# A change to a kernel

A Trainium2 kernel in raw Bass. Each change is traced through the code before it is run; then its result is given, and at the end why.

## The inputs

From the reference program:

~~~python
kernel_name = 'mk_metaformer_d1_conv_nhwc256_r2_9c6d52'
~~~

The reference program's inputs, by name, type and shape:

~~~text
x: float32 [1, 256, 64, 128]
L0_conv_protein_pair: float32 [1, 256, 256, 64]
L0_conv_compound_pair: float32 [1, 64, 64, 64]
L0_conv_z_mask: float32 [1, 256, 64, 1]
L0_conv_ln_w: float32 [128]
L0_conv_ln_b: float32 [128]
L0_conv_lnc_w: float32 [64]
L0_conv_lnc_b: float32 [64]
L0_conv_gate_w: float32 [128, 64]
L0_conv_gate_b: float32 [64]
L0_conv_lin_w: float32 [128, 64]
L0_conv_lin_b: float32 [64]
L0_conv_eg_w: float32 [128, 128]
L0_conv_eg_b: float32 [128]
L0_conv_as_w: float32 [64, 128]
L0_conv_as_b: float32 [128]
L0_ffn_Wr: float32 [128, 8]
L0_ffn_br: float32 [8]
L0_ffn_ln_g: float32 [8, 128]
L0_ffn_ln_b: float32 [8, 128]
L0_ffn_W1: float32 [8, 128, 512]
L0_ffn_b1: float32 [8, 512]
L0_ffn_W2: float32 [8, 512, 128]
L0_ffn_b2: float32 [8, 128]
~~~

## The kernel

This version passes the check below. Parts that the changes do not touch are left out, as marked.

~~~python
import numpy as np
import concourse.bass as bass
from concourse import mybir
from contextlib import ExitStack
f32 = mybir.dt.float32
bf16 = mybir.dt.bfloat16
ALU = mybir.AluOpType
ACT = mybir.ActivationFunctionType
AX = mybir.AxisListType
P = 128
NP, NC, E, C = 256, 64, 128, 64
IC = NP // P
TG = 4
GROUPS = IC * NC // TG
GH = GROUPS // IC
# ... lines 16 to 18 left out
NE, D, H = 8, 128, 512
HC = H // P
NL = NE - 1
NG = 2 * NL
N = NP * NC
RB = 2
TR = RB * P
CAP = N + TR
# ... lines 27 to 29 left out
ROWS = NL * CAP + TR
SCALE = 16.0
ROW = D + 8
# ... lines 33 to 43 stand in the diff
u32 = mybir.dt.uint32
def pipeline(eng, count, unroll, stages, depth=2, before=None, after=None):
    longest = max(max(lag) if isinstance(lag, tuple) else lag for lag, _ in stages)
    peel = -(-(longest + depth) // unroll)
    def step(n, u, top):
        for lag, stage in stages:
            if isinstance(lag, tuple):
                at_work = [not isinstance(n, int) or 0 <= n - l < top for l in lag]
                if any(at_work):
                    stage(n, u, at_work)
                continue
            if isinstance(n, int) and not 0 <= n - lag < top:
                continue
            stage(n - lag, (u - lag) % unroll)
    for n in range(peel * unroll):
        if before and n % unroll == 0:
            before(n)
        step(n, n % unroll, count)
    if after:
        assert after[0] >= count - 1
    with eng.Fori(peel, count // unroll) as t:
        if before:
            before(t * unroll)
        for u in range(unroll):
            step(t * unroll + u, u, count)
    if after and after[0] == count - 1:
        after[1]()
    for n in range(count, count + longest):
        if before and n % unroll == 0:
            before(n)
        step(n, n % unroll, count)
        if after and after[0] == n:
            after[1]()
def wait_reuse(eng, sem, n, depth, base=0):
    if isinstance(n, int) and n < depth:
        if base:
            eng.wait_ge(sem, base)
        return
    eng.wait_ge(sem, n + (base - depth + 1))
def two_lists(eng, stages, before=None):
# ... lines 84 to 103 left out
def build(nc, x, pp, cp, z_mask, ln_w, ln_b, lnc_w, lnc_b, gate_w, gate_b, lin_w, lin_b, eg_w, eg_b,
          as_w, as_b, Wr, br, ffn_g, ffn_b, W1, b1, W2, b2, out, g_dram, row_dram, row2_dram):
    with ExitStack() as ctx:
        def sb(name, shape, dt=f32):
            return ctx.enter_context(nc.sbuf_tensor(name, shape, dt))
# ... lines 109 to 112 left out
        AB = ABz[:, NC:NC + IC * C * NC].rearrange("p (h c j) -> p h c j", h=IC, c=C)
        ABT = sb("ABT", [P, C // 2, P])
        CPz = sb("CPz", [P, C, NC])
        B = sb("B", [P, NC, C])
        CPraw = B
# ... lines 118 to 140 stand in the diff
        xnm, xvv, xrs, xsh = (work[:, a:a + 64].rearrange("p (s t) -> p s t", s=4) for a in (5296, 5360, 5424, 5488))
        Mk = sb("Mk", [P, IC * NC])
        Wz = sb("Wz", [P, 2 * C + E])
        colv = sb("colv", [P, 8])
        asz = sb("asz", [P, 2, E])
        asr = AB[:, 0, 0:2, :].rearrange("p c j -> p (c j)")
        Wr_ident = sb("Wr_ident", [P, NE + P])
        Wrs = Wr_ident[:, 0:NE]
        ident = Wr_ident[:, NE:]
# ... lines 150 to 159 left out
        xk = ABTf[:, 0:2048].rearrange("p (s t e) -> p s t e", s=4, t=TG)
        L = work[:, 3072:3584].rearrange("p (j e) -> p j e", e=NE)
        M1, M2, S1, S2, DL, LT, PA, PB, PT, PID = range(10)
        idx = sb("idx", [P, NC], u32)
        tot = sb("tot", [P, NG], bf16)
        run = sb("run", [P, NG])
        IG = sb("IG", [P, NG])
# ... lines 167 to 171 left out
        tau = sb("tau", [P, 1])
        taui = work[:, 5608:5609].bitcast(i32)
        nti = work[:, 0:2 * NG].bitcast(i32).rearrange("p (v g) -> p v g", v=2)
# ... lines 175 to 186 stand in the diff
                self.oh = take(oh, NE * nj).rearrange("p (j e) -> p j e", e=NE)
                self.rank = take(rank, NG * nj).rearrange("p (g j) -> p g j", g=NG)
                self.ohp = take(ohp, NG * nj // 2).bitcast(bf16).rearrange("p (g j) -> p g j", g=NG)
# ... lines 190 to 195 stand in the diff
        W1s = flat[:, 8192:12288].rearrange("p (e h) -> p e h", e=NE)
        W2s = flat[:, 12288:16384].rearrange("p (e k d) -> p e k d", e=NE, k=HC)
        b1r = CPz[0:1, :, :].rearrange("p c j -> p (c j)")
        ABf = AB[:, :, :, :].rearrange("p h c j -> p (h c j)")
        b2s = ABf[0:1, 0:NE * D]
        b2p = ABf[0:1, 1024:2560].bitcast(bf16).rearrange("p (r n) -> p r n", r=3)
# ... lines 202 to 213 stand in the diff
        gbT = ABf[:, 3200:3216]
        Am = ABf[:, 3328:4352].rearrange("p (e m) -> p e m", e=NE)
        Hf = ABf[:, 0:2 * RB * H].rearrange("p (e q h) -> p e q h", e=2, q=2)
# ... lines 217 to 221 left out
        mean16 = ABf[0:1, 4352:4480]
        ps = [ctx.enter_context(nc.psum_tensor(f"ps{i}", [P, 512], f32)) for i in range(8)]
        S = {n: sem(n) for n in (
# ... lines 225 to 233 stand in the diff
        s = type("S", (), S)
        x_loaded = [sem(f"x_loaded{u}") for u in range(XS)]
        g_stored = [sem(f"g_stored{u}") for u in range(4)]
        g_loaded = [sem(f"g_loaded{u}") for u in range(4)]
        pp_loaded = [sem(f"pp_loaded{u}") for u in range(IC)]
        moved = [sem(f"moved{u}") for u in range(4)]
        scattered = sem("scattered")
        fw_loaded = sem("fw_loaded")
# ... lines 242 to 251 left out
        def _(sp):
# ... lines 253 to 257 left out
            def load_x(n, u):
# ... lines 259 to 265 left out
                if u % 4 == 0:
                    for q in range(2):
                        sp.dma_start(CPraw[q * C:(q + 1) * C, bass.ds(n * 2, 8), :],
                                     cpv[:, bass.ds(n * 2, 8), :]).then_inc(s.cp_loaded, 16)
            for n in range(GROUPS):
                load_x(n, n % XS)
            for h in range(IC):
                if h == 0:
                    for v in range(4):
                        sp.wait_ge(g_stored[v], 16 * (GROUPS // 4))
                else:
# ... lines 277 to 298 stand in the diff
                sp.dma_start(rows_of[NL * CAP:ROWS, :].rearrange("(p b) r -> p b r", b=RB), pad[:, :, 0:width]).then_inc(s.pads_out, 16)
            sp.wait_ge(s.cnt_done, 1)
            for v, (rows_of, width) in enumerate(lists):
                _, counts = nc.values_load_multi_w_load_instructions(nti[0:1, 1, v * NL:(v + 1) * NL], [mybir.EngineType.SP],
                                                                     min_val=0, max_val=N)
                for g in range(NL):
                    sp.dma_start(rows_of[bass.ds(counts[g] + g * CAP, TR), :].rearrange("(p b) r -> p b r", b=RB),
                                 pad[:, :, 0:width]).then_inc(s.pads_out, 16)
            sp.wait_ge(s.f_step, FSTEPS)
            for r in range(3):
                sp.dma_start(b2K[r:r + 1, :], b2p[:, r, :]).then_inc(s.b3f_dma, 16)
# ... lines 310 to 314 left out
            def load_tile(n, u, c, p):
# ... lines 316 to 321 left out
                rows_of, width = lists[p]
# ... lines 323 to 325 left out
        def _(pool):
# ... lines 327 to 337 left out
            pool.affine_select(out=ident[:, :], in_=ident[:, :], compare_op=ALU.not_equal, fill=1.0,
                               base=0, pattern=[[-1, P]], channel_multiplier=1).then_inc(s.p_setup, 1)
# ... lines 340 to 342 left out
            pool.affine_select(out=tri[:, :], in_=tri[:, :], compare_op=ALU.is_ge, fill=0.0,
                               base=-1, pattern=[[1, P]], channel_multiplier=-1).then_inc(s.p_setup, 1)
# ... lines 345 to 360 left out
            rs_x(0, 0)
            for n in range(GROUPS):
                if n % XB == 1 and n // XB + 1 < GROUPS // XB:
# ... lines 364 to 375 stand in the diff
                    if n >= 4:
                        pool.wait_ge(moved[n % 4], 16 * TG * (n // 4))
                    for j in range(TG * n, TG * (n + 1)):
                        pool.indirect_dma_start(row_dram, bass.IndirectOffsetOnAxis(ap=idx[:, j:j + 1], axis=0),
                                                rows[:, j, :], None).then_inc(moved[n % 4], 16)
                def set_keep(b):
                    pool.memset(choices[b].keep, 1.0).then_inc(s.keep_set, 1)
                    pool.wait_ge(s.keep_set, 2 * b + 1)
                    pool.memset(choices[b].keep[:, :, 0:1], 0.0).then_inc(s.keep_set, 1)
                def scatter(j0, j1):
                    for j in range(j0, j1):
# ... lines 387 to 394 stand in the diff
                        move_rows(g)
                    pool.wait_ge(s.blk_done, 2 * PAIRS)
                    set_keep(1)
                    set_keep(2)
# ... lines 399 to 413 stand in the diff
            last_row = pool.to_reg(ROWS - 1)
            def store_tile(n, u, c, p):
                pool.wait_ge(s.y_done, n + 1)
                pool.sem_inc(s.store_next, 1)
                for b in range(RB):
# ... lines 419 to 421 left out
                    else:
                        pool.indirect_dma_start(out_rows, bass.IndirectOffsetOnAxis(ap=Rw[:, u, b, TOK:TOK + 1].bitcast(u32), axis=0),
                                                Rw[:, u, b, 0:D], None, bounds_check=last_token, oob_is_err=False).then_inc(o_stored[u], 16)
# ... lines 425 to 428 left out
        def _(act):
            col = lambda a: a.rearrange("(p o) -> p o", o=1)
# ... lines 431 to 450 left out
            def norm_x(n, u):
# ... lines 452 to 455 left out
                for t in (2, 3):
                    c = u % XB * TG + t
                    i = act.activation(zh[:, u % 2, t, :], xr[:, u, t, :], ACT.Identity, bias=xsh[:, v, c:c + 1],
                                       scale=xrs[:, v, c:c + 1])
# ... lines 460 to 485 left out
            for h in range(IC):
                for m in range(C // 2 // 4):
                    act.wait_ge(s.abT_psum, h * 8 + m + 1)
# ... lines 489 to 495 stand in the diff
                                   ps[2 + m % 4][:, :].rearrange("p (c j) -> p c j", c=8), ACT.Copy).then_inc(s.blk_copied, 1)
                for q in range(PAIRS):
                    if q >= 4 or h:
                        act.wait_ge(s.blk_done, PAIRS * h + q - 3 if q >= 4 else PAIRS * h)
                    act.activation(ppc[:, q % 4, :, :, :], PPb[:, :, :].rearrange("p i (k c) -> p c k i", c=C)[:, 2 * q:2 * q + 2, :, :],
# ... lines 501 to 543 stand in the diff
                        a = act.activation(W2h[:, e, 0, :, :], W2s[:, e, :, :], ACT.Copy, scale=SCALE)
                    a.then_inc(s.w2_high, 1)
                    act.activation(mean16, meanw[0:1, :], ACT.Copy, scale=SCALE)
                    act.wait_ge(s.ft_setup, 1)
                    act.activation(gbT, ps[7][:, 0:2 * NE], ACT.Copy).then_inc(s.gb_kept, 1)
                    act.wait_ge(s.gb_kept, 1)
# ... lines 550 to 556 stand in the diff
            def xT_high(n, u, c, p):
                act.wait_ge(s.xT_psum, n + 1)
                act.activation(xTp[:, u % 5, 0, :], ps[u % 2][:, 0:TR], ACT.Copy).then_inc(s.xT_hi, 1)
# ... lines 560 to 572 left out
        def _(dve):
# ... lines 574 to 576 left out
            def stat_x(b):
                st, m = xstats, xmv
# ... lines 579 to 658 left out
            for q in range(2):
                lo, hi = q * C, (q + 1) * C
                dve.tensor_copy(CPz[lo:hi, q::2, :], CPraw[lo:hi, :, q::2].rearrange("k j c -> k c j")).then_inc(s.cp_done, 1)
            def choose(b):
                h, j0, j1 = BATCHES[b]
                nj, c = j1 - j0, choices[b]
                tails = [TAIL * b]
                def tail(i):
                    i.then_inc(s.tail, 1)
                    tails[0] += 1
                    dve.wait_ge(s.tail, tails[0])
# ... lines 670 to 680 stand in the diff
                    tail(dve.tensor_tensor(c.eqs, L[:, j0:j1, :], bc(c.m12[:, M1 + r, :]), ALU.is_equal))
                    tail(dve.tensor_tensor(c.eqs, c.eqs, k8, ALU.mult))
                    tail(dve.tensor_reduce(c.m12[:, S1 + r, :], c.eqs, AX.X, ALU.max))
# ... lines 684 to 695 left out
                for v, group in ((0, PT), (1, PID)):
                    i = dve.tensor_tensor(c.ohp[:, v * NL:(v + 1) * NL, :], c.m12[:, group, :].rearrange("p (o j) -> p o j", o=1).broadcast_to(lj),
                                          over(IG[:, v * NL:(v + 1) * NL], lj), ALU.is_equal)
# ... lines 699 to 711 stand in the diff
                dve.tensor_copy(rows[:, j0:j1, TOK:TOK + 1].rearrange("p j o -> p (j o)").bitcast(i32), tokid[:, h, j0:j1])
                dve.tensor_tensor(run[:, :], run[:, :], ps[7][:, 64:64 + NG], ALU.add)
                tail(dve.tensor_tensor(c.base, c.base, ps[7][:, 0:NG], ALU.add))
                if b == len(BATCHES) - 1:
                    dve.tensor_copy(nti[:, 1, :], run[:, :]).then_inc(s.cnt_done, 1)
# ... lines 717 to 720 left out
                if h:
                    for u in range(4):
                        dve.wait_ge(moved[u], 16 * NC // 4)
# ... lines 724 to 726 left out
                dve.wait_ge(s.w_given, b + 1)
                dve.tensor_scalar(rows[:, j0:j1, WLO:WHI + 1], rows[:, j0:j1, WLO:WHI + 1], 1.0 / SCALE, None, ALU.mult).then_inc(s.tail_done, 1)
# ... lines 729 to 801 stand in the diff
                i.then_inc(s.table, 1)
                steps[0] += 1
                dve.wait_ge(s.table, steps[0])
# ... lines 805 to 878 left out
        def _(pe):
# ... lines 880 to 898 left out
            def proj(n, u):
                pe.wait_ge(s.zT_copied, n + 1)
                wait_reuse(pe, s.ab_done, n, 2)
                for t in range(TG):
                    o = ps[2 + 2 * (u % 2) + t // 2][:, (t % 2) * 256:(t % 2) * 256 + 256]
                    i = pe.matmul(o, zT[:, u % 2, t, :], Wz[:, :], start=True, stop=True)
                i.then_inc(s.proj_done, 1)
# ... lines 906 to 912 stand in the diff
                for m in range(C // 2 // 4):
                    if h:
# ... lines 915 to 917 left out
                    if m < 2 and h:
                        pe.wait_ge(s.bT_copied, GH * h)
                    for a in range(4):
# ... lines 921 to 928 stand in the diff
                def beside_zeros(k, c, d):
                    at = NC + (k * C + c) * NC
# ... lines 931 to 933 left out
                for m in range(8):
                    if m >= 4:
                        pe.wait_ge(s.blk_copied, 8 * h + m - 3)
                    elif h:
                        pe.wait_ge(s.as_mul, GH * h)
                        pe.wait_ge(s.x1T_copied, GH * h)
                    for a in range(0, 8, 2):
# ... lines 941 to 943 left out
                        pe.wait_ge(s.pp_copied, PAIRS * h + c // 2 + 1)
                        for d in range(2):
# ... lines 946 to 997 stand in the diff
            def xT(n, u, c, p):
                if p:
# ... lines 1000 to 1062 left out
~~~

## The check

Each version is built for the chip and then run in the instruction-level simulator with its race detector on. The run must end, and the outputs must be finite and agree with the reference within bounds. A version can fail by a data race, a semaphore race, a deadlock, NaN or inf, wrong values, a read of memory that it has not written, or a refusal by the build. The simulator fills memory that was never written with NaN and refuses most reads of bytes that still belong to an earlier tile. The race detector takes semaphore waits and drains, with what follows from them, as order. Queue order serves between TensorE's matmuls and transposes, except in the row-tile case below; on another engine it does not order a compute instruction's write after an earlier compute instruction's read, whatever the distance. It also counts as data races, when nothing orders them, two engines on one PSUM bank and 32-partition quadrant, reads included; two matmuls from different row tiles of one tiling mode into one bank and quadrant; and two Pool instructions in which different Q7 cores both read or both write the same 16 partitions, the cores being counted from each operand's start partition. A wait on an engine's compute instruction covers its earlier compute instructions. Most reads of SBUF or PSUM bytes last written under another tensor's name are refused, padding included.

## Change 1, to the kernel above

~~~diff
--- before.py
+++ after.py
@@ -33,11 +33,11 @@
 R1, RS, SH, WLO, WHI, TOK, POS = range(D, D + 7)
 XN = ROW
 ROW2 = ROW + D
-X1LAG = 4
-STEPS = GH + X1LAG
-SPLIT = 28
+HEAD = 4
+SPLIT = 32
 BATCHES = ((0, 0, NC), (1, 0, SPLIT), (1, SPLIT, NC))
-AHEAD = 7
+AHEAD = 10
+MAGIC = float(0x5F3759DF)
 BIG = 3.0e38
 f16 = mybir.dt.float16
 i32 = mybir.dt.int32
@@ -118,23 +118,17 @@
         rows = sb("rows", [P, NC, ROW])
         xr = rows[:, :, :].rearrange("p j r -> p (j r)")[:, 0:XS * TG * E].rearrange("p (s t e) -> p s t e", s=XS, t=TG)
         work = sb("work", [P, 5632])
+        bh = work[:, 0:512].rearrange("p (s e) -> p s e", s=2)
+        bT = work[:, 1024:1536].rearrange("p (s e) -> p s e", s=2)
+        bst = work[:, 512:896].rearrange("p (j v) -> p j v", v=6)
+        x1st = work[:, 1536:1920].rearrange("p (j v) -> p j v", v=6)
         zh = work[:, 0:1024].rearrange("p (s t e) -> p s t e", s=2, t=TG)
         zT = work[:, 1024:2048].rearrange("p (s t e) -> p s t e", s=2, t=TG)
         ppc = work[:, 0:2048].rearrange("p (s d k i) -> p s d k i", s=4, d=2, k=IC)
         x1T = work[:, 2048:3072].rearrange("p (s t e) -> p s t e", s=2, t=TG)
         sg = work[:, 2048:5120].rearrange("p (s t w) -> p s t w", s=4, t=TG)
         gr = work[:, 3584:5632].rearrange("p (s t e) -> p s t e", s=4, t=TG)
-        stats_ = sb("stats", [P, 96])
-        mv_ = sb("mv", [P, 80])
-        vv_ = sb("vv", [P, 24])
-        rs_ = sb("rs", [P, 24])
-        shift_ = sb("shift", [P, 8])
-        stats2 = stats_[:, :].rearrange("p (s t v) -> p s t v", s=2, t=2 * TG)
-        mv2 = mv_[:, :].rearrange("p (s v t) -> p s v t", s=2, v=5)
-        vv2, rs2 = (a[:, :].rearrange("p (s t) -> p s t", s=2) for a in (vv_, rs_))
-        shift2 = shift_[:, :].rearrange("p (s t) -> p s t", s=2)
-        rsm_ = sb("rsm", [P, 8])
-        rsm2 = rsm_[:, :].rearrange("p (s t) -> p s t", s=2)
+        bsc = sb("bsc", [P, 2, NC])
         half = sb("half", [P, XB * TG])
         xstats = work[:, 5120:5216].rearrange("p (t v) -> p t v", t=XB * TG)
         xmv = work[:, 5216:5296].rearrange("p (v t) -> p v t", v=5)
@@ -175,12 +169,13 @@
         ntf = work[:, 64:64 + 8 * NG].rearrange("p (v g) -> p v g", v=8)
         Q = work[:, 320:328]
         gbM = sb("gbM", [2 * NE, 2 * NE])
-        TAIL, FSTEPS = 25, 16
+        STATS = 16
+        TAIL, FSTEPS = STATS + 23, 16
         EL = 4
         first_row = work[0:1, 512:512 + 2 * TP].bitcast(i32)
         experts = work[0:1, 768:768 + EL + 2 * TP + RING].bitcast(i32)
         class Choice:
-            def __init__(self, space, nj, eqs, oh, rank, ohp, keep, m12, base):
+            def __init__(self, space, nj, eqs, oh, rank, ohp, keep, m12, base, stat):
                 def take(start, size):
                     return space[:, start:start + size]
                 self.eqs = take(eqs, NE * nj).rearrange("p (j e) -> p j e", e=NE)
@@ -190,6 +185,7 @@
                 self.keep = take(keep, NG * nj // 2).bitcast(bf16).rearrange("p (g j) -> p g j", g=NG)
                 self.m12 = take(m12, 10 * nj).rearrange("p (v j) -> p v j", v=10)
                 self.base = take(base, NG)
+                self.stat = take(stat, 11 * nj)
         flat = PPb[:, :, :].rearrange("p a b -> p (a b)")
         W1h = flat[:, 0:4096].bitcast(f16).rearrange("p (e r h) -> p e r h", e=NE, r=2)
         W2h = flat[:, 4096:8192].bitcast(f16).rearrange("p (e r k d) -> p e r k d", e=NE, r=2, k=HC)
@@ -202,12 +198,15 @@
         b2K = ABf[:, 2560:3072].bitcast(bf16)
         nk = NG * SPLIT // 2
         at = 4480 + 2 * NE * SPLIT
-        choices = [Choice(work, NC, 2048, 2560, 2048, 2944, 4224, 3584, 4672),
-                   Choice(ABf, SPLIT, 4480, 4480 + NE * SPLIT, at, at + 2 * nk, at + 3 * nk, at + 4 * nk, at + 4 * nk + 10 * SPLIT),
-                   Choice(work, NC - SPLIT, 0, 512, 1024, 2816, 3712, 4608, 5376)]
-        at += 4 * nk + 10 * SPLIT + NG
+        choices = [Choice(work, NC, 2048, 2560, 2048, 2944, 4224, 3584, 4672, 4704),
+                   Choice(ABf, SPLIT, 4480, 4480 + NE * SPLIT, at, at + 2 * nk, at + 3 * nk, at + 4 * nk, at + 4 * nk + 10 * SPLIT,
+                          at + 4 * nk + 10 * SPLIT + NG),
+                   Choice(work, NC - SPLIT, 0, 512, 1024, 2816, 3712, 4608, 5376, 3584)]
+        at += 4 * nk + 21 * SPLIT + NG
         choices[2].keep = ABf[:, at:at + NG * (NC - SPLIT) // 2].bitcast(bf16).rearrange("p (g j) -> p g j", g=NG)
         at += NG * (NC - SPLIT) // 2
+        choices[2].stat = ABf[:, at:at + 11 * (NC - SPLIT)]
+        at += 11 * (NC - SPLIT)
         pad = ABf[:, at:at + RB * ROW2].rearrange("p (b r) -> p b r", b=RB)
         assert at + RB * ROW2 <= IC * C * NC
         gbn = ABf[0:2 * NE, 3072:3200]
@@ -225,9 +224,9 @@
             "w_loaded u_loaded v_setup p_setup t_setup cp_loaded cp_done "
             "x_normP x_normA norm_step x_shift x_prod x_stat x_aggr x_var x_rs zT_psum zT_copied proj_done sig_done ab_done "
             "abT_psum abT_copied pp_copied blk_done blk_copied "
-            "stat_done aggr w_var var_done rs_done b_step b_ready b_norm bT_psum bT_copied as_done as_mul x1_done "
-            "x1T_psum x1T_copied x1_kept logit_psum logit_done "
-            "rs_kept tail w_given rank_psum keep_set tail_done "
+            "b_step b_ready b_norm bT_psum bT_copied as_done as_mul x1_done x1_stat "
+            "x1T_psum x1T_copied logit_psum logit_done "
+            "tail w_given rank_psum keep_set tail_done "
             "table Q_done tbl_psum cnt_done tbl_done pads_out pad_set "
             "gbM_step f_step ft_setup gb_kept am_done w1_high w2_high b3f_dma "
             "store_next xn_done xT_psum xT_hi xT_lo y_psum y_done".split())}
@@ -277,22 +276,22 @@
                     sp.wait_ge(s.tail_done, 1)
                 sp.wait_ge(s.blk_done, PAIRS * (h + 1))
                 def load_gates(n, u):
-                    wait_reuse(sp, s.x1_kept, n, 4, GH * h)
-                    wait_reuse(sp, s.x1T_psum, n, 4, GH * h)
+                    wait_reuse(sp, s.x1_done, n, 4, GH * h)
                     sp.dma_start(gr[:, u, :, :].rearrange("p t e -> p (t e)"),
                                  g4[:, bass.ds(n + GH * h, 1), :].rearrange("p a q -> p (a q)")).then_inc(g_loaded[u], 16)
                     sp.dma_start(xk[:, u, :, :].rearrange("p t e -> p (t e)"),
                                  xg[h:h + 1, :, bass.ds(n, 1), :].rearrange("h p n q -> p (h n q)")).then_inc(g_loaded[u], 16)
-                def next_half(n, u):
+                for n in range(GH):
+                    load_gates(n, n % 4)
                     if h == 0:
                         pp_piece(1, n)
-                pipeline(sp, GH, 4, [(0, load_gates), (0, next_half)], depth=4)
-            sp.dma_start(W1s, W1.rearrange("e d h -> d e h")).then_inc(fw_loaded, 16)
-            sp.dma_start(W2s, W2.rearrange("e (k p) d -> p e k d", p=P)).then_inc(fw_loaded, 16)
-            sp.dma_start(b1r, b1.rearrange("(o e) d -> o (e d)", o=1)).then_inc(fw_loaded, 16)
-            sp.dma_start(gbn[0:NE, :], ffn_g).then_inc(fw_loaded, 16)
-            sp.dma_start(gbn[NE:, :], ffn_b).then_inc(fw_loaded, 16)
-            sp.dma_start(b2s, b2.rearrange("(o e) d -> o (e d)", o=1)).then_inc(fw_loaded, 16)
+                    if h == 1 and n == GH // 2:
+                        sp.dma_start(W1s, W1.rearrange("e d h -> d e h")).then_inc(fw_loaded, 16)
+                        sp.dma_start(W2s, W2.rearrange("e (k p) d -> p e k d", p=P)).then_inc(fw_loaded, 16)
+                        sp.dma_start(b1r, b1.rearrange("(o e) d -> o (e d)", o=1)).then_inc(fw_loaded, 16)
+                        sp.dma_start(gbn[0:NE, :], ffn_g).then_inc(fw_loaded, 16)
+                        sp.dma_start(gbn[NE:, :], ffn_b).then_inc(fw_loaded, 16)
+                        sp.dma_start(b2s, b2.rearrange("(o e) d -> o (e d)", o=1)).then_inc(fw_loaded, 16)
             sp.wait_ge(s.pad_set, 2)
             lists = ((row_dram, ROW), (row2_dram, ROW2))
             for rows_of, width in lists:
@@ -364,12 +363,6 @@
                     rs_x(n // XB + 1, n // XB + 1)
                 norm_x(n, n % XS)
             for h in range(IC):
-                def power(i, u, at_work):
-                    lo, hi = 0 if at_work[0] else TG, 3 * TG if at_work[1] else TG
-                    pool.wait_ge(s.var_done, i + (1 + STEPS * h))
-                    if not isinstance(i, int) or i < GH + 2:
-                        wait_reuse(pool, s.b_norm, i, 2, GH * h)
-                    pool.tensor_tensor(rs2[:, u % 2, lo:hi], vv2[:, u % 2, lo:hi], half[:, 0:hi - lo], ALU.pow).then_inc(s.rs_done, 1)
                 def move_rows(n):
                     if n == 0:
                         pool.wait_ge(s.tail_done, 1)
@@ -387,8 +380,7 @@
                         pool.indirect_dma_start(row_dram, bass.IndirectOffsetOnAxis(ap=idx[:, j:j + 1], axis=0),
                                                 rows[:, j, :], None).then_inc(scattered, 16)
                 if h == 0:
-                    pipeline(pool, GH, 2, [((0, X1LAG), power)])
-                    pool.wait_ge(s.tail, 12)
+                    pool.wait_ge(s.tail, 1)
                     set_keep(0)
                 else:
                     for g in range(AHEAD):
@@ -399,15 +391,10 @@
                     pool.memset(pad[:, :, :], 0.0).then_inc(s.pad_set, 1)
                     pool.wait_ge(s.pad_set, 1)
                     pool.memset(pad[:, :, TOK:POS + 1].bitcast(i32), 1 << 20).then_inc(s.pad_set, 1)
-                    for i in range(STEPS):
-                        power(i, i % 2, [i < GH, i >= X1LAG])
-                        if i % 2 == 0 and AHEAD + i // 2 < GH:
-                            move_rows(AHEAD + i // 2)
-                        if i == GH:
-                            pool.wait_ge(s.tail_done, 2)
-                        if i >= GH:
-                            scatter(TG * (i - GH), TG * (i - GH + 1))
-                    scatter(TG * X1LAG, SPLIT)
+                    for g in range(AHEAD, GH):
+                        move_rows(g)
+                    pool.wait_ge(s.tail_done, 2)
+                    scatter(0, SPLIT)
                     pool.wait_ge(s.tail_done, 3)
                     scatter(SPLIT, NC)
             last_token = pool.to_reg(N - 1)
@@ -489,7 +476,16 @@
                     act.activation(ABT[:, 4 * m:4 * m + 4, :].rearrange("p a i -> p (a i)"), ps[m % 2][:, :], ACT.Copy).then_inc(s.abT_copied, 1)
                 if h == 0:
                     act.wait_ge(s.cp_done, 2)
+                def weights(b):
+                    _, j0, j1 = BATCHES[b]
+                    act.wait_ge(s.tail, TAIL * b + STATS + 15)
+                    for col, scale in ((WLO, 1.0), (WHI, -1.0)):
+                        a = act.activation(rows[:, j0:j1, col:col + 1].rearrange("p j o -> p (j o)"), choices[b].m12[:, DL, :],
+                                           ACT.Sigmoid, scale=scale)
+                    a.then_inc(s.w_given, 1)
                 act.wait_ge(pp_loaded[h], 16 * 16)
+                if h:
+                    act.wait_ge(s.tail, 1)
                 def blk_copy(m):
                     act.wait_ge(s.blk_done, PAIRS * h + 4 * m + 4)
                     act.activation(B[:, :, 8 * m:8 * m + 8].rearrange("p j c -> p c j"),
@@ -501,43 +497,40 @@
                                    ACT.Copy).then_inc(s.pp_copied, 1)
                     if q >= 6 and q % 4 == 2:
                         blk_copy(q // 4 - 1)
+                        if h and q == 10:
+                            weights(0)
                 blk_copy(PAIRS // 4 - 1)
-                def await_norm(n, u):
-                    act.wait_ge(s.b_ready, n + (1 + GH * h))
-                    wait_reuse(act, s.bT_psum, n, 2, GH * h)
-                def bT_copy(n, u):
-                    act.wait_ge(s.bT_psum, n + (1 + GH * h))
-                    wait_reuse(act, s.as_done, n, 2, GH * h)
-                    act.activation(zT[:, u % 2, 0:2, :].rearrange("p t e -> p (t e)"), ps[u % 2][:, 0:256], ACT.Copy).then_inc(s.bT_copied, 1)
-                def norm_b(n, u):
-                    w = u % 2
+                g0 = GH * h
+                def norm_b(n):
+                    act.wait_ge(s.b_ready, 2 * h + (1 if n < HEAD else 2))
+                    wait_reuse(act, s.bT_psum, n, 2, g0)
                     for t in range(TG):
-                        i = act.activation(zh[:, w, 0:2, :].rearrange("p a e -> p (a e)")[:, t * C:(t + 1) * C],
-                                           B[:, bass.ds(n * TG + t, 1), :].rearrange("p a c -> p (a c)"), ACT.Identity,
-                                           bias=shift2[:, w, t:t + 1], scale=rsm2[:, w, t:t + 1])
+                        j = n * TG + t
+                        i = act.activation(bh[:, n % 2, t * C:(t + 1) * C], B[:, j, :], ACT.Identity, bias=bsc[:, 1, j:j + 1], scale=bsc[:, 0, j:j + 1])
                     i.then_inc(s.b_norm, 1)
-                def await_logit(n, u):
-                    act.wait_ge(s.logit_psum, n + (1 + GH * h))
-                def x1T_copy(n, u):
-                    act.wait_ge(s.x1T_psum, n + (1 + GH * h))
-                    wait_reuse(act, s.logit_psum, n, 2, GH * h)
-                    if h:
-                        act.wait_ge(moved[u], (n // 4) * (16 * TG) + 16 * TG)
-                    act.activation(x1T[:, u % 2, :, :].rearrange("p t e -> p (t e)"), ps[4 + u % 2][:, :], ACT.Copy).then_inc(s.x1T_copied, 1)
-                    act.activation(rows[:, bass.ds(n * TG, TG), 0:D], gr[:, u, :, :], ACT.Copy).then_inc(s.x1_kept, 1)
-                def logit_copy(n, u):
-                    act.activation(L[:, bass.ds(n * TG, TG), :], ps[6][:, :].rearrange("p (t e) -> p t e", t=TG)[:, :, 0:NE],
+                def bT_copy(n):
+                    act.wait_ge(s.bT_psum, n + (1 + g0))
+                    wait_reuse(act, s.as_done, n, 2, g0)
+                    act.activation(bT[:, n % 2, :], ps[n % 2][:, 0:256], ACT.Copy).then_inc(s.bT_copied, 1)
+                def x1T_copy(n):
+                    act.wait_ge(s.x1T_psum, n + (1 + g0))
+                    wait_reuse(act, s.logit_psum, n, 2, g0)
+                    act.activation(x1T[:, n % 2, :, :].rearrange("p t e -> p (t e)"), ps[4 + n % 2][:, :], ACT.Copy).then_inc(s.x1T_copied, 1)
+                def logit_copy(n):
+                    act.wait_ge(s.logit_psum, n + (1 + g0))
+                    act.activation(L[:, n * TG:(n + 1) * TG, :], ps[6][:, :].rearrange("p (t e) -> p t e", t=TG)[:, :, 0:NE],
                                    ACT.Copy).then_inc(s.logit_done, 1)
-                def weights(b):
-                    _, j0, j1 = BATCHES[b]
-                    act.wait_ge(s.tail, TAIL * b + 15)
-                    for col, scale in ((WLO, 1.0), (WHI, -1.0)):
-                        a = act.activation(rows[:, j0:j1, col:col + 1].rearrange("p j o -> p (j o)"), choices[b].m12[:, DL, :],
-                                           ACT.Sigmoid, scale=scale)
-                    a.then_inc(s.w_given, 1)
-                pipeline(act, GH, 4, [(0, await_norm), (1, bT_copy), (0, norm_b),
-                                      (6, await_logit), (4, x1T_copy), (6, logit_copy)],
-                         after=(GH - 1, lambda: weights(1)) if h else None)
+                for t in range(GH + 4):
+                    if t < GH:
+                        norm_b(t)
+                    if 0 <= t - 1 < GH:
+                        bT_copy(t - 1)
+                    if 0 <= t - 3 < GH:
+                        x1T_copy(t - 3)
+                    if 0 <= t - 4:
+                        logit_copy(t - 4)
+                    if h and t == SPLIT // TG + 5:
+                        weights(1)
                 if h:
                     act.wait_ge(fw_loaded, 16 * 6)
                     for e in range(NE):
@@ -550,7 +543,7 @@
                     for e in range(NE):
                         a = act.activation(Am[:, e, :], ident[:, :], ACT.Identity, bias=gbT[:, NE + e:NE + e + 1], scale=gbT[:, e:e + 1])
                     a.then_inc(s.am_done, 1)
-                weights(2 * h)
+                    weights(2)
             for e in range(NE):
                 act.wait_ge(s.ft_setup, e + 2)
                 act.activation(W1h[:, e, 0, :], ps[e % 4][:, :], ACT.Copy).then_inc(s.w1_high, 1)
@@ -670,11 +663,32 @@
                 over = lambda a, shape: a.rearrange("p (t o) -> p t o", o=1).broadcast_to(shape)
                 k8 = K8[:, :].rearrange("p (o e) -> p o e", o=1).broadcast_to([P, nj, NE])
                 bc = lambda a: over(a, [P, nj, NE])
+                dve.wait_ge(s.x1_stat, GH * h + j1 // TG)
+                sc = c.stat[:, 0:3 * nj].rearrange("p (v j) -> p v j", v=3)
+                v, y, hv, sq = (c.stat[:, a * nj:(a + 2) * nj].rearrange("p (v j) -> p v j", v=2) for a in (3, 5, 7, 9))
+                st = x1st[:, j0:j1, :]
+                dve.tensor_tensor(sc[:, 0, :], st[:, :, 1], st[:, :, 4], ALU.add)
+                dve.tensor_tensor(sc[:, 1, :], st[:, :, 1], st[:, :, 4], ALU.subtract)
+                tail(dve.tensor_tensor(sc[:, 2, :], st[:, :, 2], st[:, :, 5], ALU.add))
+                dve.tensor_scalar(sc[:, 0, :], sc[:, 0, :], -0.5, None, ALU.mult)
+                tail(dve.tensor_tensor(sc[:, 1, :], sc[:, 1, :], sc[:, 1, :], ALU.mult))
+                tail(dve.scalar_tensor_tensor(sc[:, 2, :], sc[:, 1, :], D / 4.0, sc[:, 2, :], ALU.mult, ALU.add))
+                dve.tensor_scalar(v[:, 0, :], sc[:, 2, :], 1.0 / D, 1e-5, ALU.mult, ALU.add)
+                tail(dve.tensor_scalar(v[:, 1, :], sc[:, 2, :], (1.0 + 1e-5) / D, 1e-10, ALU.mult, ALU.add))
+                dve.tensor_scalar(hv, v, -0.5, None, ALU.mult)
+                tail(dve.tensor_scalar(y.bitcast(i32), v.bitcast(i32), 1, None, ALU.arith_shift_right))
+                tail(dve.tensor_scalar(y.bitcast(i32), y.bitcast(i32), -1.0, MAGIC, ALU.mult, ALU.add))
+                for _ in range(3):
+                    tail(dve.tensor_tensor(sq, y, y, ALU.mult))
+                    tail(dve.tensor_tensor(sq, sq, hv, ALU.mult))
+                    tail(dve.scalar_tensor_tensor(y, sq, 1.5, y, ALU.add, ALU.mult))
+                sh, dv = (rows[:, j0:j1, q:q + 1].rearrange("p j o -> p (j o)") for q in (SH, RS))
+                dve.tensor_scalar(dv, y[:, 1, :], 1.0, None, ALU.mult)
+                tail(dve.tensor_tensor(sc[:, 0, :], sc[:, 0, :], y[:, 1, :], ALU.mult))
+                assert tails[0] == TAIL * b + STATS
+                dve.tensor_scalar(sh, sc[:, 0, :], 1.0, None, ALU.add)
                 dve.wait_ge(s.logit_done, GH * h + j1 // TG)
-                dve.wait_ge(s.x1T_copied, GH * h + j1 // TG)
-                dve.wait_ge(s.x1_kept, GH * h + j1 // TG)
-                dve.wait_ge(s.rs_kept, GH * h + j1 // TG)
-                tail(dve.tensor_tensor(L[:, j0:j1, :], L[:, j0:j1, :], bc(rows[:, j0:j1, R1:R1 + 1].rearrange("p j o -> p (j o)")), ALU.mult))
+                tail(dve.tensor_tensor(L[:, j0:j1, :], L[:, j0:j1, :], bc(y[:, 0, :]), ALU.mult))
                 tail(dve.tensor_tensor(L[:, j0:j1, :], L[:, j0:j1, :], brb[:, :].rearrange("p (o e) -> p o e", o=1).broadcast_to([P, nj, NE]), ALU.add))
                 for r in range(2):
                     tail(dve.tensor_reduce(c.m12[:, M1 + r, :], L[:, j0:j1, :], AX.X, ALU.max))
@@ -699,13 +713,10 @@
                 tail(i)
                 dve.wait_ge(s.keep_set, 2 * b + 2)
                 fl = lambda a: a.rearrange("p g j -> p (g j)")
+                dve.tensor_scalar(c.base, IG[:, :], float(CAP), -1.0, ALU.mult, ALU.add)
                 tail(dve.tensor_tensor_scan(fl(c.rank), fl(c.keep), fl(c.ohp), 0.0, ALU.mult, ALU.add))
+                dve.tensor_tensor(c.base, c.base, run[:, :], ALU.add)
                 tail(dve.tensor_copy(tot[:, :], c.rank[:, :, nj - 1:nj].rearrange("p g o -> p (g o)")))
-                dve.tensor_scalar(c.base, IG[:, :], float(CAP), -1.0, ALU.mult, ALU.add)
-                sh, dv = (rows[:, j0:j1, q:q + 1].rearrange("p j o -> p (j o)") for q in (SH, RS))
-                tail(dve.tensor_tensor(sh, sh, dv, ALU.mult))
-                dve.tensor_tensor(c.base, c.base, run[:, :], ALU.add)
-                tail(dve.tensor_scalar(sh, sh, -1.0, 1.0, ALU.mult, ALU.add))
                 dve.wait_ge(s.rank_psum, b + 1)
                 if h == 0:
                     dve.memset(rows[:, :, POS + 1:], 0.0)
@@ -729,73 +740,64 @@
             for h in range(IC):
                 dve.wait_ge(s.blk_copied, 8 * h + 8)
                 g0 = GH * h
-                def statistics(i, u, at_work):
-                    w = u % 2
-                    lo, hi = 0 if at_work[0] else TG, 2 * TG if at_work[1] else TG
-                    if at_work[0]:
-                        for t in range(TG):
-                            b = dve.bn_stats(stats2[:, w, t, :], B[:, bass.ds(i * TG + t, 1), :].rearrange("p a c -> p (a c)"))
-                    if at_work[1]:
-                        dve.wait_ge(s.x1_done, i + (1 + g0 - X1LAG))
-                        for t in range(TG):
-                            b = dve.bn_stats(stats2[:, w, TG + t, :], gr[:, (u - X1LAG) % 4, t, :])
-                    b.then_inc(s.stat_done, 1)
-                    if not isinstance(i, int) or 2 <= i < GH + 2:
-                        dve.wait_ge(s.b_ready, i + (g0 - 1))
-                    if not isinstance(i, int) or i >= X1LAG + 2:
-                        dve.wait_ge(s.rs_kept, i + (g0 - X1LAG - 1))
-                    dve.wait_ge(s.stat_done, i + (1 + STEPS * h))
-                    st, m = stats2[:, w, lo:hi, :], mv2[:, w, :, lo:hi]
-                    dve.tensor_tensor(m[:, 1, :], st[:, :, 1], st[:, :, 4], ALU.add)
-                    dve.tensor_tensor(m[:, 2, :], st[:, :, 1], st[:, :, 4], ALU.subtract)
-                    dve.tensor_tensor(m[:, 4, :], st[:, :, 2], st[:, :, 5], ALU.add).then_inc(s.aggr, 1)
-                    dve.wait_ge(s.aggr, i * 2 + (1 + 2 * STEPS * h))
-                    dve.tensor_scalar(m[:, 0, :], m[:, 1, :], 0.5, None, ALU.mult)
-                    dve.tensor_tensor(m[:, 3, :], m[:, 2, :], m[:, 2, :], ALU.mult).then_inc(s.aggr, 1)
-                    dve.wait_ge(s.aggr, i * 2 + (2 + 2 * STEPS * h))
-                    m = mv2[:, w, :, :]
-                    for at, part, width in ((at_work[0], slice(0, TG), C), (at_work[1], slice(TG, 2 * TG), D)):
-                        if at:
-                            a = dve.scalar_tensor_tensor(m[:, 1, part], m[:, 3, part], width / 4.0, m[:, 4, part], ALU.mult, ALU.add)
-                    a.then_inc(s.w_var, 1)
-                    dve.wait_ge(s.w_var, i + (1 + STEPS * h))
-                    if at_work[0]:
-                        a = dve.tensor_scalar(vv2[:, w, 0:TG], m[:, 1, 0:TG], 1.0 / C, 1e-5, ALU.mult, ALU.add)
-                    if at_work[1]:
-                        dve.tensor_scalar(vv2[:, w, TG:2 * TG], m[:, 1, TG:], 1.0 / D, 1e-5, ALU.mult, ALU.add)
-                        a = dve.tensor_scalar(vv2[:, w, 2 * TG:], m[:, 1, TG:], (1.0 + 1e-5) / D, 1e-10, ALU.mult, ALU.add)
-                    a.then_inc(s.var_done, 1)
-                def deviations(i, u, at_work):
-                    w = (u - 1) % 2
-                    dve.wait_ge(s.rs_done, i + STEPS * h)
-                    if at_work[1] and h:
-                        dve.wait_ge(moved[(u - X1LAG - 1) % 4], (i - X1LAG - 1) // 4 * (16 * TG) + 16 * TG)
-                    if at_work[1]:
-                        at = bass.ds((i - X1LAG - 1) * TG, TG)
-                        dve.tensor_scalar(rows[:, at, R1:RS + 1].rearrange("p t v -> p v t"),
-                                          rs2[:, w, TG:].rearrange("p (v t) -> p v t", v=2), 1.0, None, ALU.mult)
-                        dve.tensor_scalar(rows[:, at, SH:SH + 1].rearrange("p t o -> p (t o)"), mv2[:, w, 0, TG:], 1.0, None,
-                                          ALU.mult).then_inc(s.rs_kept, 1)
-                    if at_work[0]:
-                        if not isinstance(i, int) or i >= 3:
-                            dve.wait_ge(s.b_norm, i + (g0 - 2))
-                        elif h:
-                            dve.wait_ge(s.b_norm, g0)
-                        mask = Mk[:, bass.ds((i - 1) * TG + GH * TG * h, TG)]
-                        dve.tensor_tensor(rsm2[:, w, :], rs2[:, w, 0:TG], mask, ALU.mult).then_inc(s.b_step, 1)
-                        dve.wait_ge(s.b_step, (i - 1) * 2 + (1 + 2 * GH * h))
-                        dve.scalar_tensor_tensor(shift2[:, w, :], mv2[:, w, 0, 0:TG], -1.0, rsm2[:, w, :], ALU.mult, ALU.mult).then_inc(s.b_step, 1)
-                        dve.wait_ge(s.b_step, (i - 1) * 2 + (2 + 2 * GH * h))
-                        dve.tensor_tensor(shift2[:, w, :], shift2[:, w, :], mask, ALU.add).then_inc(s.b_ready, 1)
-                def gate_b(n, u4):
+                steps = [0]
+                def bstep(i):
+                    i.then_inc(s.b_step, 1)
+                    steps[0] += 1
+                    dve.wait_ge(s.b_step, steps[0] + h * 2 * 18)
+                def stat_b(j0, j1):
+                    for j in range(j0, j1):
+                        i = dve.bn_stats(bst[:, j, :], B[:, j, :])
+                    return i
+                def scale_b(j0, j1, i):
+                    nj = j1 - j0
+                    st = bst[:, j0:j1, :]
+                    m1, m2, m4, y = (work[:, a:a + nj] for a in (896, 960, 1920, 1984))
+                    hv, sq = (work[:, a:a + nj] for a in (512, 560))
+                    mask = Mk[:, GH * TG * h + j0:GH * TG * h + j1]
+                    bstep(i)
+                    dve.tensor_tensor(m1, st[:, :, 1], st[:, :, 4], ALU.add)
+                    dve.tensor_tensor(m2, st[:, :, 1], st[:, :, 4], ALU.subtract)
+                    bstep(dve.tensor_tensor(m4, st[:, :, 2], st[:, :, 5], ALU.add))
+                    dve.tensor_scalar(m1, m1, -0.5, None, ALU.mult)
+                    bstep(dve.tensor_tensor(m2, m2, m2, ALU.mult))
+                    bstep(dve.scalar_tensor_tensor(m4, m2, C / 4.0, m4, ALU.mult, ALU.add))
+                    bstep(dve.tensor_scalar(m4, m4, 1.0 / C, 1e-5, ALU.mult, ALU.add))
+                    dve.tensor_scalar(hv, m4, -0.5, None, ALU.mult)
+                    bstep(dve.tensor_scalar(y.bitcast(i32), m4.bitcast(i32), 1, None, ALU.arith_shift_right))
+                    bstep(dve.tensor_scalar(y.bitcast(i32), y.bitcast(i32), -1.0, MAGIC, ALU.mult, ALU.add))
+                    for _ in range(3):
+                        bstep(dve.tensor_tensor(sq, y, y, ALU.mult))
+                        bstep(dve.tensor_tensor(sq, sq, hv, ALU.mult))
+                        bstep(dve.scalar_tensor_tensor(y, sq, 1.5, y, ALU.add, ALU.mult))
+                    bstep(dve.tensor_tensor(bsc[:, 0, j0:j1], y, mask, ALU.mult))
+                    bstep(dve.tensor_tensor(m1, m1, bsc[:, 0, j0:j1], ALU.mult))
+                    dve.tensor_tensor(bsc[:, 1, j0:j1], m1, mask, ALU.add).then_inc(s.b_ready, 1)
+                def gate_b(n):
                     dve.wait_ge(s.as_done, n + (1 + g0))
-                    dve.wait_ge(g_loaded[u4], (n // 4) * 32 + (32 + 32 * 4 * h))
-                    v = ps[2 + u4 % 2][:, :].rearrange("p (t e) -> p t e", t=TG)
-                    dve.tensor_tensor(gr[:, u4, :, :], v, gr[:, u4, :, :], ALU.mult).then_inc(s.as_mul, 1)
+                    dve.wait_ge(g_loaded[n % 4], (n // 4) * 32 + (32 + 32 * 4 * h))
+                    v = ps[2 + n % 2][:, :].rearrange("p (t e) -> p t e", t=TG)
+                    dve.tensor_tensor(gr[:, n % 4, :, :], v, gr[:, n % 4, :, :], ALU.mult).then_inc(s.as_mul, 1)
+                    if h:
+                        dve.wait_ge(moved[n % 4], (n // 4) * (16 * TG) + 16 * TG)
                     dve.wait_ge(s.as_mul, n + (1 + g0))
-                    dve.tensor_tensor(gr[:, u4, :, :], gr[:, u4, :, :], xk[:, u4, :, :], ALU.add).then_inc(s.x1_done, 1)
-                pipeline(dve, GH, 4, [(X1LAG, gate_b), ((0, X1LAG), statistics), ((1, X1LAG + 1), deviations)],
-                         after=(GH, lambda: choose(1)) if h else None)
+                    dve.tensor_tensor(rows[:, n * TG:(n + 1) * TG, 0:D], gr[:, n % 4, :, :], xk[:, n % 4, :, :], ALU.add).then_inc(s.x1_done, 1)
+                    dve.wait_ge(s.x1_done, n + (1 + g0))
+                    for t in range(TG):
+                        i = dve.bn_stats(x1st[:, n * TG + t, :], rows[:, n * TG + t, 0:D])
+                    i.then_inc(s.x1_stat, 1)
+                if h:
+                    dve.wait_ge(s.b_norm, GH)
+                scale_b(0, HEAD * TG, stat_b(0, HEAD * TG))
+                stat_b(16, 32)
+                gate_b(0)
+                stat_b(32, 48)
+                gate_b(1)
+                scale_b(HEAD * TG, NC, stat_b(48, NC))
+                for n in range(2, GH):
+                    gate_b(n)
+                    if h and n == SPLIT // TG + 2:
+                        choose(1)
                 choose(2 * h)
             steps = [0]
             def step(i):
@@ -906,7 +908,7 @@
             pipeline(pe, GROUPS, 4, [(0, zT_x), (1, proj)])
             pe.wait_ge(s.ab_done, GROUPS)
             def ranks(b):
-                pe.wait_ge(s.tail, TAIL * b + 18)
+                pe.wait_ge(s.tail, TAIL * b + STATS + 18)
                 pe.matmul(ps[7][:, 0:NG], tri[:, :], tot[:, :], start=True, stop=True)
                 pe.matmul(ps[7][:, 64:64 + NG], allone[:, :], tot[:, :], start=True, stop=True).then_inc(s.rank_psum, 1)
             for h in range(IC):
@@ -921,8 +923,6 @@
                         c = 2 * (4 * m + a)
                         i = pe.transpose(ps[m % 2][:, a * P:(a + 1) * P], AB[:, h, c:c + 2, :].rearrange("p c j -> p (c j)"), ident[:, :])
                     i.then_inc(s.abT_psum, 1)
-                if h:
-                    ranks(0)
                 pe.wait_ge(s.abT_copied, h * 8 + 8)
                 pe.wait_ge(s.cp_done, 2)
                 whole = NC + IC * C * NC + NC
@@ -946,52 +946,66 @@
                             for k in range(IC):
                                 i = pe.matmul(o, ppc[:, c // 2 % 4, d, k, :], beside_zeros(k, c + d, d), start=False, stop=(d == 1 and k == IC - 1))
                         i.then_inc(s.blk_done, 1)
+                    if h and m == 1:
+                        ranks(0)
                 pe.wait_ge(s.blk_copied, 8 * h + 8)
                 g0 = GH * h
-                def bT(n, u):
+                def b_trans(n):
                     pe.wait_ge(s.b_norm, n + (1 + g0))
                     wait_reuse(pe, s.bT_copied, n, 2, g0)
                     for a in range(2):
-                        i = pe.transpose(ps[u % 2][:, a * P:(a + 1) * P], zh[:, u % 2, a, :], ident[:, :])
+                        i = pe.transpose(ps[n % 2][:, a * P:(a + 1) * P], bh[:, n % 2, a * P:(a + 1) * P], ident[:, :])
                     i.then_inc(s.bT_psum, 1)
-                def as_mm(n, u):
+                def as_mm(n):
                     pe.wait_ge(s.bT_copied, n + (1 + g0))
-                    if not (isinstance(n, int) and n < 2):
+                    if n >= 2:
                         pe.wait_ge(s.as_mul, n + (g0 - 1))
                     for a in range(2):
-                        o = ps[2 + u % 2][:, a * 256:(a + 1) * 256]
-                        i = pe.matmul(o, zT[:, u % 2, a, :], asz[:, :, :].rearrange("p a e -> p (a e)"), start=True, stop=True)
+                        o = ps[2 + n % 2][:, a * 256:(a + 1) * 256]
+                        i = pe.matmul(o, bT[:, n % 2, a * P:(a + 1) * P], asz[:, :, :].rearrange("p a e -> p (a e)"), start=True, stop=True)
                     i.then_inc(s.as_done, 1)
-                def x1T_mm(n, u):
+                def x1T_mm(n):
                     pe.wait_ge(s.x1_done, n + (1 + g0))
                     wait_reuse(pe, s.x1T_copied, n, 2, g0)
                     for t in range(TG):
-                        i = pe.transpose(ps[4 + u % 2][:, t * P:(t + 1) * P], gr[:, u, t, :], ident[:, :])
+                        i = pe.transpose(ps[4 + n % 2][:, t * P:(t + 1) * P], rows[:, n * TG + t, 0:D], ident[:, :])
                     i.then_inc(s.x1T_psum, 1)
-                def logit(n, u):
+                def logit(n):
                     pe.wait_ge(s.x1T_copied, n + (1 + g0))
                     wait_reuse(pe, s.logit_done, n, 1, g0)
                     for t in range(TG):
-                        i = pe.matmul(ps[6][:, t * P:(t + 1) * P], x1T[:, u % 2, t, :], Wr_ident[:, 0:P], start=True, stop=True)
+                        i = pe.matmul(ps[6][:, t * P:(t + 1) * P], x1T[:, n % 2, t, :], Wr_ident[:, 0:P], start=True, stop=True)
                     i.then_inc(s.logit_psum, 1)
-                pipeline(pe, GH, 4, [(0, bT), (1, as_mm), (3, x1T_mm), (5, logit)],
-                         after=(GH - 1, lambda: ranks(1)) if h else None)
+                for t in range(GH + 4):
+                    if t < GH:
+                        b_trans(t)
+                    if 0 <= t - 1 < GH:
+                        as_mm(t - 1)
+                    if 0 <= t - 3 < GH:
+                        x1T_mm(t - 3)
+                    if 0 <= t - 4:
+                        logit(t - 4)
+                    if h and t == SPLIT // TG + 5:
+                        ranks(1)
                 if h:
                     pe.wait_ge(fw_loaded, 16 * 6)
                     pe.matmul(ps[7][:, 0:2 * NE], gbn, gbM[:, :], start=True, stop=True).then_inc(s.ft_setup, 1)
                     pe.wait_ge(s.gb_kept, 1)
                 if h:
                     ranks(2)
+            def fold(e):
+                pe.matmul(ps[e % 4][:, :], Am[:, e, :], W1s[:, e, :], start=True, stop=False)
+                pe.matmul(ps[e % 4][:, :], mean16, b1r[:, e * H:(e + 1) * H], start=False, stop=True).then_inc(s.ft_setup, 1)
+            pe.wait_ge(s.am_done, 1)
+            for e in range(4):
+                fold(e)
             pe.wait_ge(s.Q_done, 1)
             for k in range(4):
                 i = pe.matmul(ps[6][0:1, k * P:(k + 1) * P], Q[:, k:k + 1], ident[:, :], start=True, stop=True)
             i.then_inc(s.tbl_psum, 1)
-            pe.wait_ge(s.am_done, 1)
-            for e in range(NE):
-                if e >= 4:
-                    pe.wait_ge(s.f_step, 2 + e - 4)
-                pe.matmul(ps[e % 4][:, :], Am[:, e, :], W1s[:, e, :], start=True, stop=False)
-                pe.matmul(ps[e % 4][:, :], mean16, b1r[:, e * H:(e + 1) * H], start=False, stop=True).then_inc(s.ft_setup, 1)
+            for e in range(4, NE):
+                pe.wait_ge(s.f_step, 2 + e - 4)
+                fold(e)
             pe.wait_ge(s.f_step, FSTEPS)
             pe.wait_ge(s.b3f_dma, 48)
             pe.wait_ge(s.tbl_done, 1)
~~~

### Trace

1. Hunks in order.
- Constants: HEAD=4, SPLIT 28→32, AHEAD 7→10, MAGIC.
- SBUF: `bh`, `bT`, `bst`, `x1st` become views of `work`. `bsc` is added; stats, mv, vv, rs, shift and rsm go.
- TAIL becomes STATS+23=39, and Choice gains `stat` (11*nj).
- Semaphores: `x1_stat` is added; `x1_kept`, `rs_kept`, `var_done` and others go.
- SP: gate loads are unrolled and the weight loads move to h=1, n=8.
- Pool: `power` is gone, `set_keep(0)` waits for tail 1, and the moves are reordered.
- ACT: new loops; weights(0) moves to q==10 and weights(1) to t==13.
- DVE: Newton square roots in `choose` and `scale_b`; x1 goes straight into `rows`.
- PE: new loops; ranks(0) moves after m==1, and four folds come before Q_done.

2. Layout. GROUPS=2*64/4=32, so GH=16. For `choices[1]`: eqs 4480:4736, oh 4736:4992, rank 4992:5440, ohp 5440:5664, keep 5664:5888, m12 5888:6208, base 6208:6222, stat 6222:6574. For `choices[2]`, keep is 6574:6798 and stat 6798:7150. `pad` ends at 7678, under 8192. `choices[0].stat` is work 4704:5408, inside 5632 and clear of base 4672:4686. The regions are disjoint where they are live together.

3. Does scratch overwrite live statistics in `scale_b`? `bst` is 512:896 at 6 floats per j, so j 0..15 is 512:608. With nj=48, hv is 512:560 and sq 560:608; both lie in rows already consumed. With nj=16 they are written after `bstep(m4)`, the last read of st. m1 896:944, m2 960:1008, m4 1920:1968 and y 1984:2032 avoid `x1st` 1536:1920 and `bT` 1024:1536.

4. Count of `bstep`: statistics 1, m4 2, m2 3, variance 4 and 5, shift 6, magic 7, nine Newton steps 16, scale 17, m1 18. The base `h * 2 * 18` matches. The last tensor_tensor of the first call reads m1 and has no `bstep` of its own. Before m1 is rewritten, gate_b(0) waits as_done, which follows b_ready through ACT and PE, so the write is ordered.

5. `bsc` at h=1: ACT's sixteen norm_b reads precede `dve.wait_ge(s.b_norm, GH)`. ACT waits b_ready 2h+1 for n<4 and 2h+2 afterwards. as_mm(1), which gate_b(1) needs, uses only norm_b(0) and norm_b(1), so the second scale is reached.

6. Tail counts: 1 sum, 2 square, 3 variance, 4 v, 5 shift, 6 magic, 15 after Newton, 16 shift product. The assert holds. Two old tails on sh were removed, so 25-2=23. Weights keep 15 and ranks keep 18, each offset by STATS.

7. Arithmetic. hv=-0.5v and y=(sq+1.5)*y is the Newton step for a reciprocal root. MAGIC and the integer seed are rounded in fp32 to about 128 units, which three steps absorb. The shift column is -mean*rs+1, as before. The shift has integer views on input and output; the Trainium skill's page on DVE raw-bit mode makes logical shifts exact on the lane, and this one shifts positive words.

8. h=1 aliases. ppc (work 0:2048) overwrites `x1st`. ACT does `act.wait_ge(s.tail, 1)`, and tail 1 follows all three reads of st. Pool's keep at 4224:4672 lies in `gr`, whose readers are now only DVE's gate_b calls, done by x1_stat 16. ABT over `xk`: PE transposes for h=1 follow logit(15), which follows x1_done 16. SP refills gr only after tail_done 1.

9. Is there a cycle at ranks(0) and weights(0)? ACT at q=7 waits blk_done 36, which PE meets in m=1. PE then waits tail 34, which needs logit_done 16 and set_keep(0), both available. ACT at q=10 waits blk_done 39 and 40, met before ranks(0), then gives the weights. DVE then reaches tail_done. The chain closes.

10. choose(1) on DVE comes after gate_b(10). PE at t=13 needs as_mul for gate_b(10), x1_done 11 and logit_done 9; all are issued before choose(1) blocks. ACT at t=13 needs as_done 11, x1T_psum 11 and logit_psum 10. ranks(1) and weights(1) are both reachable.

11. ps[7]: the gbn matmul follows x1T_mm(15), hence gate_b(15), hence choose(1), whose reads of ps[7] end in a tail. Early weight loads go to flat, CPz and ABf 0:1024 and 3072:3200, after blk_done 64. `choices[1]` starts at 4480, so nothing collides. Early folds wait am_done, after all copies from banks 0 to 3.

12. Moves. gate_b at h=1 waits moved[n%4] for its own group before it writes `rows`. Pool issues groups 10..15 after set_keep, and nothing it waits on there depends on a later gate_b.

13. Columns of `rows`. The old `deviations` wrote `rows[:, at, R1:RS + 1]`, two columns, and SH. The new `choose` writes only SH and RS: `for q in (SH, RS)`; the R1 multiply now uses `y[:, 0, :]`. The moves still send the full `rows[:, j, :]`, 136 columns, R1=128 included. Who writes column 128 now? gate_b writes 0:D, so it does not. Weights, TOK, POS and `rows[:, :, POS + 1:]` cover others.

14. Could the x loads have filled it? `xr` covers the first XS*512 floats of 8704, and XS cannot exceed 17. XS is in a left-out line; the `u % 4 == 0` load pattern suggests at most 16, which is 8192 floats. Row 60's R1 is at 60*136+128=8288, and rows 61 to 63 are beyond. Those R1 elements then have no printed writer. The passing code clears the otherwise unused column POS+1 explicitly, which points to the same need for R1.

15. Weighing. Waits, counts and aliases close. The remaining fault is the lost R1 initialisation, read first by the h=0 row moves of j=60..63 in group 15. Whether left-out lines initialise `rows`, and whether a copy of an unused unwritten word is refused, is not visible. The forecast is a never-written read at that indirect DMA, held with moderate confidence.

Verdict before the run: it reads memory that it has not written, or goes out of bounds (chance of passing: 48 in 100).

### Result

The version read memory that it had not written, or went out of bounds.

~~~text
RuntimeError: Attempt to read data for sbuf tensor rows (id: 11) accessed memory that's partially uninitialized
~~~

## Trying a fix

Steps 13 to 15 found it: `rows` in the message is the tensor whose full 136 columns `move_rows` sends, while column R1=128 lost its writer. The message gives no column, so group 15 as first reader stays likely. The copy of `y` should again cover `R1:RS + 1`.

~~~diff
--- before.py
+++ after.py
@@ -683,6 +683,7 @@
                     tail(dve.tensor_tensor(sq, sq, hv, ALU.mult))
                     tail(dve.scalar_tensor_tensor(y, sq, 1.5, y, ALU.add, ALU.mult))
-                sh, dv = (rows[:, j0:j1, q:q + 1].rearrange("p j o -> p (j o)") for q in (SH, RS))
-                dve.tensor_scalar(dv, y[:, 1, :], 1.0, None, ALU.mult)
+                sh = rows[:, j0:j1, SH:SH + 1].rearrange("p j o -> p (j o)")
+                dv = rows[:, j0:j1, R1:RS + 1].rearrange("p j v -> p v j")
+                dve.tensor_scalar(dv, y, 1.0, None, ALU.mult)
                 tail(dve.tensor_tensor(sc[:, 0, :], sc[:, 0, :], y[:, 1, :], ALU.mult))
                 assert tails[0] == TAIL * b + STATS
~~~

Each batch now writes R1 and RS from both planes of `y`, restoring the old contents before any row moves. R1 takes the same place in the order as RS, the instruction and tail counts stay, and the shapes are both 2 by nj. The main risk is a second fault in the large change, such as an alias or race in a left-out line, which the first read error hid. Chance of passing: 77 in 100.

The patched version passed the check.

The run confirms that storing both planes of `y` ends the refused read, and the check found no second fault behind it; the patched version was not run on a chip. The patch cures the fault. It gives up only the change's dropped R1 store. If nothing downstream uses R1, which left-out lines would decide, the patch changes no output and the words it fills matter only to the check. A zero memset of R1 beside `dve.memset(rows[:, :, POS + 1:], 0.0)` would be another place in that case. That group 15 reads first rests on step 14's guess at the left-out XS, and the run does not test it.

## Why change 1 failed

The rule, that most reads of never-written bytes are refused, the row moves' source reads here among them, comes from the check: a copy of a whole record reads every column it sends, whatever its consumer uses. Before the change, `deviations` stored `rows[:, at, R1:RS + 1]` for every token, and the moves waited for `tail_done`, so every row was complete. If nothing downstream uses R1, which rests on left-out lines, a chip would likely move meaningless words and only the checker would object (not run on a chip).

The trace in hindsight. The forecast was right, by the real cause. Step 13 decided it. Step 9 has a false number: blk_done 36 "which PE meets in m=1"; each m gives four increments, so 33 to 36 come in m=0 and 37 to 40 in m=1. The conclusion there stands. Step 5 is incomplete: in queue order as_mm(1) also stands behind b_trans(2), so norm_b(2) is needed too; b_ready 2h+1 still admits it, and the conclusion holds. Step 14 rested on a guess that XS is "at most 16"; its value is in left-out lines, so the j=60..63 of step 15 is only what that guess gives, and a smaller XS exposes earlier rows. The failing run and the patched version together settle the doubt whether left-out lines fill all of R1: they do not. They also show that a copy of an unwritten word is refused, but not whether any consumer uses R1.

To carry over. When a change stops storing part of a record, check whether any read or copy still covers that part, and whether something else has written it for every row by then.
